# Two-layer graph network: softmax aggregation, then edge-gated attention over 212,500 edges

A Trainium2 kernel in raw Bass, and a series of changes to it. Each change is traced through the code, then its result is given.

The kernel is written per engine, and every cross-engine order is a semaphore count. Layer 0 sums exponentially weighted source features per destination; `chunk_loop` then carries 14 chunks of seven node tiles through transposes, matmuls, layer normalization and the query, key and value product, with `feat`, `ys` and `qkv` in two slots. Layer 1 gathers key and value rows, forms clipped scores with the edge projection, and accumulates exponentially weighted values in `sums1`. A flag read by `irregular` chooses between this grouped path, which sums edges by one-hot matmuls in groups of four tiles, and an edge-by-edge path that keeps node state in DRAM. The sync engine issues the plain loads and stores, the gpsimd engine does index patterns, cross-partition reductions, the row gathers and some copies and additions, and the tensor, scalar and vector engines compute.

## The inputs

The reference program's inputs, by name, type and shape:

~~~text
x: float32 [12500, 96]
src: int32 [212500]
dst: int32 [212500]
edge_attr_96: float32 [212500, 96]
L0_gnn_W: float32 [96, 96]
L0_gnn_b: float32 [96]
L1_gnn_Wq: float32 [96, 96]
L1_gnn_bq: float32 [96]
L1_gnn_Wk: float32 [96, 96]
L1_gnn_bk: float32 [96]
L1_gnn_We: float32 [96, 96]
L1_gnn_be: float32 [96]
L1_gnn_Wv: float32 [96, 96]
L1_gnn_bv: float32 [96]
~~~

## The kernel

This version passes the check below. Parts that the changes do not touch are left out, as marked.

~~~python
from contextlib import ExitStack
import concourse.bass as bass
from concourse import mybir
from concourse.alu_op_type import AluOpType as ALU
FP32 = mybir.dt.float32
I32 = mybir.dt.int32
U16 = mybir.dt.uint16
BF16 = mybir.dt.bfloat16
ACT = mybir.ActivationFunctionType
AX = mybir.AxisListType
DVE_ENGINE = mybir.EngineType.DVE
PE_ENGINE = mybir.EngineType.PE
POOL_ENGINE = mybir.EngineType.Pool
ACT_ENGINE = mybir.EngineType.Activation
SP_ENGINE = mybir.EngineType.SP
P = 128
NODES, EDGES, D, HEADS = 12500, 212500, 96, 8
HD = D // HEADS
NT = -(-NODES // P)
ET = -(-EDGES // P)
G = 4
RING = 4
BODY = G * RING
TURNS = -(-(ET + NT - 1) // BODY)
SCOLS = -(-((TURNS + 1) * BODY) // P)
STEPS = SCOLS * P
W0 = 2 * D
W1 = D + HEADS
C = 7
CHUNKS = NT // C
BLOCKS = 7
BT = NT // BLOCKS
TINY = 1e-37
LIMIT = 64.0
ORDERED_TILES = ET
EPS_MSG, EPS_LN, EPS_Z, CLIP = 1e-7, 1e-5, 1e-6, 5.0
def build(nc, x, ids, dst_last, dst_line, edge_t, w0, wqkv, we, out):
    ctx = ExitStack()
    with ctx:
        def sb(name, shape, dt=FP32):
            return ctx.enter_context(nc.sbuf_tensor(name, shape, dt))
        def ps(name, shape, dt=FP32):
            return ctx.enter_context(nc.psum_tensor(name, shape, dt))
        def sem(name):
            return ctx.enter_context(nc.semaphore(name))
        table0 = nc.dram_tensor("table0", (NT * P, W0), FP32, kind="Internal").ap()
        table1 = nc.dram_tensor("table1", (NT * P, 2 * D), FP32, kind="Internal").ap()
        steps_dram = nc.dram_tensor("steps_dram", (4, STEPS), I32, kind="Internal").ap()
        state0 = nc.dram_tensor("state0", (NT * P, 3 * D), FP32, kind="Internal").ap()
        message = nc.dram_tensor("message", (NT * P, D), FP32, kind="Internal").ap()
        query = nc.dram_tensor("query", (NT * P, D), FP32, kind="Internal").ap()
        key_value = nc.dram_tensor("key_value", (NT * P, 2 * D), FP32, kind="Internal").ap()
        state1 = nc.dram_tensor("state1", (NT * P, W1), FP32, kind="Internal").ap()
        projection = nc.dram_tensor("projection", (P, D), FP32, kind="Internal").ap()
# ... lines 55 to 126 left out
        onehot_flat = onehot[:, :, :, :].rearrange("p a b c -> p (a b c)")
        qkv = [t[:, 0:C * 3 * D].rearrange("p (k c) -> p k c", c=3 * D) for t in (rows_flat, onehot_flat)]
        feat = [t.rearrange("p (k c) -> p k c", c=D)
                for t in (rows_flat[:, C * 3 * D:C * 4 * D], feat1[:, :])]
        quot, done = ([rows_flat[:, (2 * a + b) * C * D:(2 * a + b + 1) * C * D].rearrange("p (k c) -> p k c", c=D)
                       for b in range(2)] for a in range(2))
        banks = ps("banks", [P, 8, 512])
        flat = banks[:, :, :].rearrange("p a b -> p (a b)")
        ps_sum0 = [banks[:, 2 * b:2 * b + 2, :].rearrange("p a (c d) -> p a c d", d=256) for b in range(2)]
        ps_trf = flat[0:D, 6 * 512:6 * 512 + C * P]
        ps_try = flat[0:D, 0:C * P]
        ps_h = banks[:, 2:4, :]
        ps_qkv = [banks[:, 4 + u % 2, 0:3 * D] for u in range(C)]
        ps_e = [banks[:, b, 0:G * D] for b in range(2)]
        ps_q = [banks[:, 2 + b, 0:G * D] for b in range(2)]
        ps_t = banks[:, 4, :].rearrange("p (a b) -> p a b", b=P)
        ps_sum1 = [banks[:, 5 + b, 0:G * W1].rearrange("p (a b) -> p a b", b=W1) for b in range(2)]
        ps_misc = banks[:, 7, :]
        s_last = sem("s_last")
        s_x = [sem(f"s_xin{b}") for b in range(BLOCKS)]
        s_w = sem("s_w")
        s_iota = sem("s_iota")
# ... lines 149 to 246 left out
        def step_values(engine, row, at, top):
            return nc.values_load_multi_w_load_instructions(
                step_tab[row:row + 1, bass.ds(at, G)], engines=[engine], min_val=0, max_val=top,
                skip_runtime_bounds_check_because=why)[1]
        qs_tiles = qs[:, :].rearrange("p (k c) -> p k c", c=D)
        def tiles(t, k, n):
            return t[:, k:k + n, :] if isinstance(k, int) else t[:, bass.ds(k, n), :]
        def chunk_loop(engine, part):
            for c in range(4):
                part(c, c % 2, c // 2, True, c >= 1, c >= 2)
            with engine.Fori(0, (CHUNKS - 4) // 2) as i:
                for b in range(2):
                    part(i * 2 + (4 + b), b, i + 2, True, True, True)
            part(CHUNKS, 0, CHUNKS // 2, False, True, True)
            part(CHUNKS + 1, 1, CHUNKS // 2, False, False, True)
        def irregular(engine, kind):
            engine.wait_ge(s_flag, 1)
            return nc.values_load_multi_w_load_instructions(
                flag[0:1, 0:1], engines=[kind], min_val=0, max_val=1,
                skip_runtime_bounds_check_because="it is 0 or 1")[1][0]
        block = ctx.enter_context(nc.Block())
        @block.sync
        def _(sp):
            sp.dma_start(last_i, dst_last.to_broadcast([P, ET])).then_inc(s_last, 16)
            for b in range(BLOCKS):
                sp.dma_start(xs[:, b * BT:(b + 1) * BT, :], x[:, b * BT:(b + 1) * BT, :]).then_inc(s_x[b], 16)
            sp.dma_start(w0_sb[:, :], w0).then_inc(s_w, 16)
            sp.dma_start(wqkv_sb[:, :], wqkv).then_inc(s_w, 16)
            sp.dma_start(we_sb[:, :], we).then_inc(s_w, 16)
            sp.wait_ge(s_step, 1)
            sp.dma_start(dst_here, dst_line[0:ET * P].rearrange("(p j) -> p j", p=P)).then_inc(s_dst, 16)
            sp.dma_start(dst_next, dst_line[1:ET * P + 1].rearrange("(p j) -> p j", p=P)).then_inc(s_dst, 16)
            for b in range(BLOCKS):
                sp.wait_ge(s_t0, b + 1)
                sp.dma_start(table0.rearrange(parts, p=P)[:, b * BT:(b + 1) * BT],
                             sums0[:, b * BT:(b + 1) * BT]).then_inc(s_t0w[b], 16)
            sp.wait_ge(s_pack, 1)
            sp.dma_start(steps_dram.rearrange("q (j s) -> (q j) s", s=P), pack_i).then_inc(s_tab, 16)
            sp.wait_ge(s_tab, 16)
            sp.dma_start(step_tab[:, :], steps_dram).then_inc(s_tab, 16)
            def edge_by_edge(tables, s_edge, s_loaded, s_done, s_stored, state, new_state, before_tile=None):
                with sp.Fori(0, ORDERED_TILES) as t:
                    sp.dma_start(e_ids, ids[bass.ds(t, 1), :]).then_inc(s_edge, 16)
                    sp.wait_ge(s_edge, t * 16 + 16)
                    sp.nop(nofuse=True)
                    if before_tile:
                        before_tile(t)
                    with sp.Fori(0, P) as u:
# ... lines 295 to 298 left out
                        for to, table, which in tables:
                            sp.dma_start(to, table[bass.ds(rows_of[which], 1), :]).then_inc(s_loaded, 16)
                        sp.wait_ge(s_done, t * P + u + 1)
                        sp.nop(nofuse=True)
                        sp.dma_start(state[bass.ds(dst, 1), :], new_state).then_inc(s_stored, 16)
                        sp.wait_ge(s_stored, t * (16 * P) + u * 16 + 16)
                        sp.nop(nofuse=True)
            with sp.If(irregular(sp, SP_ENGINE)):
                sp.wait_ge(s_add, 1)
                sp.dma_start(state0[:, 0:2 * D].rearrange(nodes, p=P), sums0).then_inc(s_prep, 16)
                sp.dma_start(state0[:, 2 * D:3 * D].rearrange(nodes, p=P), sums0[:, :, 0:D]).then_inc(s_prep, 16)
                sp.wait_ge(s_prep, 32)
                sp.wait_ge(s_msg, 1)
                sp.dma_start(message.rearrange(nodes, p=P), qs_tiles).then_inc(s_prep, 16)
                sp.wait_ge(s_prep, 48)
                edge_by_edge([(e_row[:, 0:D], message, "src"), (e_state, state0, "dst")], s_eids, s_load, s_new,
                             s_store, state0, e_state)
                sp.dma_start(sums0, state0[:, D:3 * D].rearrange(nodes, p=P)).then_inc(s_back, 16)
            with sp.Fori(0, CHUNKS // 2) as i:
                for b in range(2):
                    sp.wait_ge(s_ev, i * (2 * C) + (b + 1) * C)
                    sp.dma_start(table1.rearrange(parts, p=P)[:, bass.ds(i * (2 * C) + b * C, C)],
                                 qkv[b][:, :, D:3 * D]).then_inc(s_kvw[b], 16)
            def load_edges(at, r):
                for u, tile in enumerate(step_values(SP_ENGINE, 3, at, ET - 1)):
                    sp.dma_start(ea[0:D, r, u, :],
                                 edge_t[bass.ds(tile, 1)].rearrange("a c e -> (a c) e")).then_inc(s_ea[r], 16)
            with sp.If(1 - irregular(sp, SP_ENGINE)):
                sp.wait_ge(s_ones, 1)
                for r in range(RING):
                    load_edges(r * G, r)
# ... lines 330 to 334 left out
                    sp.wait_ge(s_ea[r], 16 * G * (TURNS + 1))
            with sp.If(irregular(sp, SP_ENGINE)):
                sp.wait_ge(s_zero, 1)
                sp.wait_ge(s_ones, 1)
                sp.wait_ge(s_qcp, CHUNKS)
                for b in range(2):
                    sp.wait_ge(s_kvw[b], 16 * (CHUNKS // 2))
                sp.dma_start(state1.rearrange(nodes, p=P), sums1).then_inc(s_prep1, 16)
                sp.dma_start(query.rearrange(nodes, p=P), qs_tiles).then_inc(s_prep1, 16)
                sp.dma_start(key_value.rearrange(nodes, p=P), table1.rearrange(parts, p=P)).then_inc(s_prep1, 16)
                sp.wait_ge(s_prep1, 48)
                def project(t):
                    sp.dma_start(ea[0:D, 0, 0, :], edge_t[bass.ds(t, 1)].rearrange("a c e -> (a c) e")).then_inc(s_tin1, 16)
                    sp.wait_ge(s_pcp, t + 1)
                    sp.nop(nofuse=True)
                    sp.dma_start(projection, rows[:, 0, 0, 0:D]).then_inc(s_pst, 16)
                    sp.wait_ge(s_pst, t * 16 + 16)
                    sp.nop(nofuse=True)
                edge_by_edge([(e_row, key_value, "src"), (e_query, query, "dst"), (e_state[:, 0:W1], state1, "dst"),
                              (e_proj, projection, "edge")], s_eids1, s_load1, s_new1, s_store1, state1,
                             e_state[:, 0:W1], project)
                sp.dma_start(sums1, state1.rearrange(nodes, p=P)).then_inc(s_back1, 16)
            with sp.Fori(0, CHUNKS // 2) as i:
                for b in range(2):
                    sp.wait_ge(s_y2, i * 2 + (b + 1))
                    sp.dma_start(out[:, bass.ds(i * (2 * C) + b * C, C)], done[b]).then_inc(s_out[b], 16)
            for b in range(2):
                sp.wait_ge(s_out[b], 16 * (CHUNKS // 2))
        @block.gpsimd
        def _(pool):
            pool.iota(iota_e, pattern=[[1, ET]], base=0, channel_multiplier=0).then_inc(s_iota, 1)
            pool.iota(iota_p, pattern=[[1, P]], base=0, channel_multiplier=0).then_inc(s_iota, 1)
            pool.iota(iota_s, pattern=[[P, SCOLS]], base=0, channel_multiplier=1).then_inc(s_iota, 1)
            pool.wait_ge(s_iota, 3)
            pool.memset(xt[D:D + 1, :, :], 1.0).then_inc(s_iota, 1)
            pool.wait_ge(s_iota, 4)
            pool.memset(ident[:, :], 1.0).then_inc(s_iota, 1)
            pool.wait_ge(s_iota, 5)
            pool.affine_select(out=ident[:, :], in_=ident[:, :], compare_op=ALU.is_equal, fill=0.0,
# ... lines 374 to 379 left out
            pool.wait_ge(s_gm, 1)
            pool.partition_all_reduce(gmax[:, 1:2], gmax[:, 0:1], P, bass.bass_isa.ReduceOp.max).then_inc(s_gall, 1)
            pool.wait_ge(s_bad, 1)
            pool.partition_all_reduce(bad[:, 2:3], bad[:, 1:2], P, bass.bass_isa.ReduceOp.max).then_inc(s_ball, 1)
            for b in range(BLOCKS):
                pool.wait_ge(s_t0w[b], 16)
# ... lines 386 to 420 left out
            def residual(c, b):
                pool.wait_ge(s_out1, c + 1)
                pool.nop(nofuse=True)
                if not isinstance(c, int):
                    pool.wait_ge(s_y2, c - 1)
                    pool.nop(nofuse=True)
                pool.tensor_tensor(ys[:, b], quot[b], tiles(xs, c * C, C), ALU.add).then_inc(s_y1, 1)
            for b in range(2):
                residual(b, b)
# ... lines 430 to 433 left out
        def _(pe):
            pe.wait_ge(s_iota, 6)
            for c in range(2 * SCOLS // 4 + 1):
                if c < 2 * SCOLS // 4:
                    pe.wait_ge(s_tin, 1 + (4 * c >= SCOLS))
                    if c:
                        pe.wait_ge(s_tcp, c)
                    for u in range(4):
                        n = 4 * c + u
# ... lines 443 to 445 left out
                else:
                    pe.wait_ge(s_tcp, c)
                    nc.tensor.transpose(ps_misc[0:4 * SCOLS, 0:P], pack[:, :, :].rearrange("p q j -> p (q j)"),
                                        ident[:, :]).then_inc(s_tps, 1)
            with pe.If(1 - irregular(pe, PE_ENGINE)):
                with pe.Fori(0, TURNS) as i:
                    for r in range(RING):
                        pe.wait_ge(s_hot, i * RING + (r + 1))
                        pe.wait_ge(s_rows[r], i * (16 * G) + 16 * G)
                        for u in range(G):
                            last = nc.tensor.matmul(ps_sum0[r % 2][:, u // 2, u % 2, 0:W0], onehot[:, r, u, :],
                                                    rows[:, r, u, :], start=True, stop=True)
                        last.then_inc(s_sum, 1)
            def products(c, b, half, enters, norms, leaves):
                if leaves:
                    pe.wait_ge(s_x1, c - 1)
                    for u in range(C):
                        last = nc.tensor.transpose(ps_try[:, u * P:(u + 1) * P], ys[:, b, u, :], ident[:, :])
                    last.then_inc(s_ytr, 1)
                if enters:
                    pe.wait_ge(s_feat, c + 1)
                    for u in range(C):
                        last = nc.tensor.transpose(ps_trf[:, u * P:(u + 1) * P], feat[b][:, u, :], ident[:, :])
                    last.then_inc(s_ftr, 1)
                if leaves:
                    pe.wait_ge(s_yt, c - 1)
                    for u in range(C):
                        if u >= 2:
                            pe.wait_ge(s_ev, (c - 2) * C + (u - 1))
                        nc.tensor.matmul(ps_qkv[u], xt[:, 1, u * P:(u + 1) * P], wqkv_sb[:, :],
                                         start=True, stop=True).then_inc(s_qkv, 1)
                if enters:
                    pe.wait_ge(s_ft, c + 1)
                    if norms:
                        pe.wait_ge(s_y, c)
                    for u in range(C):
                        last = nc.tensor.matmul(ps_h[:, u // 4, (u % 4) * D:(u % 4 + 1) * D],
                                                xt[:, 0, u * P:(u + 1) * P], w0_sb[:, :], start=True, stop=True)
                    last.then_inc(s_h, 1)
            pe.wait_ge(s_wq, 1)
            chunk_loop(pe, products)
            def scores_ahead(at, r, n, turn):
                pe.wait_ge(s_hot1, n)
                for u in range(G):
                    last = nc.tensor.transpose(ps_t[:, u, :], onehot[:, r, u, :], ident[:, :])
                last.then_inc(s_tr, 1)
                pe.wait_ge(s_ea[r], turn)
                for u in range(G):
                    last = nc.tensor.matmul(ps_e[r % 2][:, u * D:(u + 1) * D], ea[:, r, u, :], we_sb[:, :],
                                            start=True, stop=True)
                last.then_inc(s_eu, 1)
                offs = step_values(PE_ENGINE, 2, at, (NT - 1) * D)
                pe.wait_ge(s_trc, n)
                for u in range(G):
                    last = nc.tensor.matmul(ps_q[r % 2][:, u * D:(u + 1) * D], onehot_t[:, r % 2, u, :],
                                            qs[:, bass.ds(offs[u], D)], start=True, stop=True)
                last.then_inc(s_qe, 1)
            def sum_values(r, n):
                pe.wait_ge(s_vals, n)
                for u in range(G):
                    last = nc.tensor.matmul(ps_sum1[r % 2][:, u, :], onehot[:, r, u, :], vals[:, r % 2, u, :],
                                            start=True, stop=True)
                last.then_inc(s_sum1, 1)
            pe.wait_ge(s_tab, 32)
            pe.wait_ge(s_ones, 1)
            pe.wait_ge(s_ev, NT)
            pe.wait_ge(s_qcp, CHUNKS)
            with pe.If(1 - irregular(pe, PE_ENGINE)):
                scores_ahead(0, 0, 1, 16 * G)
# ... lines 515 to 524 left out
            with pe.If(irregular(pe, PE_ENGINE)):
                with pe.Fori(0, ORDERED_TILES) as t:
                    pe.wait_ge(s_tin1, t * 16 + 16)
                    nc.tensor.matmul(ps_e[0][:, 0:D], ea[:, 0, 0, :], we_sb[:, :], start=True,
                                     stop=True).then_inc(s_proj, 1)
        @block.scalar
        def _(act):
            for b in range(BLOCKS):
                act.wait_ge(s_x[b], 16)
                nc.scalar.activation(sums0[:, b * BT:(b + 1) * BT, D:W0], xs[:, b * BT:(b + 1) * BT],
                                     ACT.Relu).then_inc(s_relu, 1)
            act.wait_ge(s_gneg, 1)
            for b in range(BLOCKS):
                act.wait_ge(s_relu, b + 1)
                nc.scalar.activation(sums0[:, b * BT:(b + 1) * BT, 0:D], sums0[:, b * BT:(b + 1) * BT, D:W0],
                                     ACT.Exp, bias=gmax[:, 2:3]).then_inc(s_exp0, 1)
            def chunk(c, b, half, enters, norms, leaves):
                if leaves:
                    act.wait_ge(s_ytr, c - 1)
                    nc.scalar.copy(xt[0:D, 1, :], ps_try).then_inc(s_yt, 1)
                if enters:
                    act.wait_ge(s_ftr, c + 1)
                    nc.scalar.copy(xt[0:D, 0, :], ps_trf).then_inc(s_ft, 1)
                if leaves and (not isinstance(c, int) or c >= 4):
                    act.wait_ge(s_kvw[b], (half - 1) * 16)
                    act.wait_ge(s_qcp, c - 3)
                for u in range(C):
                    if leaves:
                        act.wait_ge(s_qkv, (c - 2) * C + (u + 1))
                        nc.scalar.copy(qkv[b][:, u, :], ps_qkv[u]).then_inc(s_ev, 1)
                    if norms and u == 3:
                        act.wait_ge(s_var, c)
                        nc.scalar.activation(std[:, :], mv[:, :, 1], ACT.Sqrt).then_inc(s_std, 1)
            chunk_loop(act, chunk)
            def copy_onehot(b, n):
                act.wait_ge(s_tr, n)
                nc.scalar.copy(onehot_t[:, b, :, :], ps_t[:, :, :]).then_inc(s_trc, 1)
            with act.If(1 - irregular(act, ACT_ENGINE)):
                copy_onehot(0, 1)
                with act.Fori(0, TURNS) as i:
                    for r in range(RING):
                        copy_onehot((r + 1) % 2, i * RING + (r + 2))
                        act.wait_ge(s_clip, i * RING + (r + 1))
                        nc.scalar.activation(vals[:, r % 2, :, D:W1], score[:, :, :], ACT.Exp).then_inc(s_exp1, 1)
            with act.If(irregular(act, ACT_ENGINE)):
                with act.Fori(0, ORDERED_TILES) as t:
                    act.wait_ge(s_proj, t + 1)
                    nc.scalar.copy(rows[:, 0, 0, 0:D], ps_e[0][:, 0:D]).then_inc(s_pcp, 1)
                    with act.Fori(0, P) as u:
                        act.wait_ge(s_clip1, t * P + u + 1)
                        nc.scalar.activation(e_prod[:, 0:HEADS], e_prod[:, 0:HEADS], ACT.Exp).then_inc(s_eexp1, 1)
            def norm(c, b, half):
                act.wait_ge(s_var1, c + 1)
                nc.scalar.activation(std[:, :], mv[:, :, 1], ACT.Sqrt).then_inc(s_std1, 1)
                if half is not None:
                    act.wait_ge(s_out[b], half * 16)
                act.wait_ge(s_scale1, c + 1)
                for u in range(C):
                    last = nc.scalar.activation(done[b][:, u, :], ys[:, b, u, :], ACT.Identity,
                                                bias=scale[:, b, u, 1:2], scale=scale[:, b, u, 0:1])
                last.then_inc(s_y2, 1)
# ... lines 586 to 591 left out
        def _(dve):
            chain = [0]
            def link(ins):
                chain[0] += 1
                ins.then_inc(s_dve, 1)
                dve.wait_ge(s_dve, chain[0])
            V = nc.vector
# ... lines 599 to 607 left out
            def count_ended(j):
                link(V.tensor_scalar(hit, end_step, stepf[:, j:j + 1], None, ALU.is_lt, ALU.add,
                                     accum_out=cnt[:, j:j + 1]))
# ... lines 611 to 660 left out
            def fill_slot(at, r, s):
                V.tensor_copy(idx[:, r, :], src_t[:, bass.ds(at, G)] if not isinstance(at, int) else src_t[:, at:at + G]
                              ).then_inc(s, 1)
            def make_onehot(at, r, u, n, s):
                rel = rel_t[:, bass.ds(at, n)] if not isinstance(at, int) else rel_t[:, at:at + n]
                ins = V.tensor_tensor(onehot[:, r, u:u + n, :], iota_n[:, :].unsqueeze(1).to_broadcast([P, n, P]),
                                      rel.unsqueeze(2).to_broadcast([P, n, P]), ALU.is_equal)
                if s is not None:
                    ins.then_inc(s, 1)
# ... lines 670 to 692 left out
            with dve.If(irregular(dve, DVE_ENGINE)):
                V.tensor_scalar(qs_tiles, xs[:, :, :], 0.0, EPS_MSG, ALU.max, ALU.add).then_inc(s_msg, 1)
                top, weight, weighted = (e_state[:, k * D:(k + 1) * D] for k in range(3))
                m = e_row[:, 0:D]
                with dve.Fori(0, ORDERED_TILES * P) as n:
                    dve.wait_ge(s_load, n * 32 + 32)
                    V.tensor_tensor(e_prod, top, m, ALU.max).then_inc(s_one, 1)
                    dve.wait_ge(s_one, n * 4 + 1)
                    V.tensor_tensor(e_diff[:, 0:D], top, e_prod, ALU.subtract).then_inc(s_one, 1)
                    V.tensor_tensor(e_diff[:, D:2 * D], m, e_prod, ALU.subtract).then_inc(s_diff, 1)
                    dve.wait_ge(s_one, n * 4 + 2)
                    V.tensor_copy(top, e_prod)
                    dve.wait_ge(s_eexp, n + 1)
                    V.tensor_tensor(weight, weight, e_diff[:, 0:D], ALU.mult)
                    V.tensor_tensor(weighted, weighted, e_diff[:, 0:D], ALU.mult)
                    V.tensor_tensor(m, m, e_diff[:, D:2 * D], ALU.mult).then_inc(s_one, 1)
                    dve.wait_ge(s_one, n * 4 + 3)
                    V.tensor_tensor(weight, weight, e_diff[:, D:2 * D], ALU.add).then_inc(s_one, 1)
                    V.tensor_tensor(weighted, weighted, m, ALU.add).then_inc(s_new, 1)
                    dve.wait_ge(s_one, n * 4 + 4)
                dve.wait_ge(s_back, 16)
            def statistics(b, c, s_in, s_bn, s_ag, s_var):
                def stats():
                    dve.wait_ge(s_in, c)
                    for u in range(C):
                        last = V.bn_stats(bn[:, u, :], ys[:, b, u, :])
                    last.then_inc(s_bn, 1)
                def aggregate():
                    dve.wait_ge(s_bn, c)
                    dve.nop(nofuse=True)
                    for u in range(C):
                        last = V.bn_aggr(mv[:, u, :], bn[:, u, :])
                    last.then_inc(s_ag, 1)
                def variance():
                    dve.wait_ge(s_ag, c)
                    V.tensor_scalar(mv[:, :, 1], mv[:, :, 1], EPS_LN, None, ALU.add).then_inc(s_var, 1)
                return stats, aggregate, variance
            def scales(b, c, s_std, s_rec, s_scale):
                dve.wait_ge(s_std, c)
                V.reciprocal(scale[:, b, :, 0], std[:, :]).then_inc(s_rec, 1)
                dve.wait_ge(s_rec, c)
                V.scalar_tensor_tensor(out=scale[:, b, :, 1], in0=mv[:, :, 0], scalar=-1.0, in1=scale[:, b, :, 0],
                                       op0=ALU.mult, op1=ALU.mult).then_inc(s_scale, 1)
            def nothing():
                pass
            def chunk(c, b, half, enters, norms, leaves):
                if enters:
                    f = feat[b]
                    n = c * 3
                    t = tiles(sums0, c * C, C)
                    V.tensor_scalar(f, t[:, :, 0:D], TINY, None, ALU.max).then_inc(s_fch, 1)
                    dve.wait_ge(s_fch, n + 1)
                    V.reciprocal(f, f).then_inc(s_fch, 1)
                    dve.wait_ge(s_fch, n + 2)
                    V.tensor_tensor(f, f, t[:, :, D:W0], ALU.mult).then_inc(s_fch, 1)
                    dve.wait_ge(s_fch, n + 3)
                    V.tensor_tensor(f, f, tiles(xs, c * C, C), ALU.add).then_inc(s_feat, 1)
                if norms:
                    dve.wait_ge(s_h, c)
                    if not isinstance(c, int) or c > 2:
                        dve.wait_ge(s_xcp, c - 2)
                        dve.wait_ge(s_ytr, c - 2)
                    for lo, hi in ((0, 4), (4, C)):
                        last = V.tensor_tensor(ys[:, 1 - b, lo:hi, :], tiles(xs, (c - 1) * C + lo, hi - lo),
                                               ps_h[:, lo // 4, 0:(hi - lo) * D].rearrange("p (a b) -> p a b", b=D),
                                               ALU.add)
                    last.then_inc(s_y, 1)
                    for step in statistics(1 - b, c, s_y, s_bn, s_ag, s_var):
                        step()
                    scales(1 - b, c, s_std, s_rec, s_scale)
                    dve.wait_ge(s_scale, c)
                    for u in range(C):
                        y = ys[:, 1 - b, u, :]
                        last = V.tensor_scalar(y, y, scale[:, 1 - b, u, 0:1], scale[:, 1 - b, u, 1:2],
                                               ALU.mult, ALU.add)
                    last.then_inc(s_x1, 1)
            chunk_loop(dve, chunk)
            V.memset(zr[:, :, :, :], 0.0).then_inc(s_add1, 1)
            dve.wait_ge(s_zero, 1)
            def add_sums(at, r, n, done):
                offs = step_values(DVE_ENGINE, 1, at, (NT - 1) * W1)
                def add(u):
                    if u == 0:
                        dve.wait_ge(s_sum1, n)
                    dve.wait_ge(s_add1, done + (u + 1))
                    acc = sums[:, bass.ds(offs[u], W1)]
                    V.tensor_tensor(acc, acc, ps_sum1[r % 2][:, u, :], ALU.add).then_inc(s_add1, 1)
                return add
            def group(at, r, n, turn, before, mid):
# ... lines 782 to 784 left out
                V.tensor_tensor(prod[:, :, :], rows[:, r, :, 0:D], ps_q[r % 2].rearrange("p (a b) -> p a b", b=D),
                                ALU.mult).then_inc(s_mid, 1)
                add(0)
                dve.wait_ge(s_mid, mid + 1)
                V.tensor_tensor(prod[:, :, :], prod[:, :, :], ps_e[r % 2].rearrange("p (a b) -> p a b", b=D),
                                ALU.mult).then_inc(s_mid, 1)
                add(1)
                dve.wait_ge(s_mid, mid + 2)
                V.tensor_reduce(score[:, :, :], prod[:, :, :].rearrange("p a (h d) -> p (a h) d", d=HD), AX.X,
                                ALU.add).then_inc(s_mid, 1)
                add(2)
                dve.wait_ge(s_mid, mid + 3)
# ... lines 797 to 799 left out
                dve.wait_ge(s_exp1, n)
                V.tensor_tensor(vals[:, r % 2, :, 0:D].rearrange("p a (h d) -> p a h d", d=HD),
                                rows[:, r, :, D:2 * D].rearrange("p a (h d) -> p a h d", d=HD),
                                vals[:, r % 2, :, D:W1].unsqueeze(3).to_broadcast([P, G, HEADS, HD]),
                                ALU.mult).then_inc(s_vals, 1)
                fill_slot(at + BODY, r, s_slot1)
            with dve.If(1 - irregular(dve, DVE_ENGINE)):
                for r in range(RING):
                    fill_slot(r * G, r, s_slot1)
                dve.wait_ge(s_kvw[1], 16 * (CHUNKS // 2))
                dve.wait_ge(s_qcp, CHUNKS)
                for r in range(2):
                    make_onehot(r * G, r, 0, G, s_hot1)
                for r in range(RING):
                    group(r * G, r, r + 1, 16 * G, add_sums((r - 1) * G, r - 1, r, (r - 1) * G) if r else None, 3 * r)
                with dve.Fori(1, TURNS) as i:
                    for r in range(RING):
                        group(i * BODY + r * G, r, i * RING + (r + 1), i * (16 * G) + 16 * G,
                              add_sums(i * BODY + (r - 1) * G, (r - 1) % RING, i * RING + r, i * BODY + (r - 1) * G),
                              i * (3 * RING) + 3 * r)
# ... lines 820 to 823 left out
            with dve.If(irregular(dve, DVE_ENGINE)):
                e_score = e_prod[:, 0:HEADS]
                weight = e_state[:, D:W1]
                with dve.Fori(0, ORDERED_TILES * P) as n:
                    dve.wait_ge(s_load1, n * 64 + 64)
                    V.tensor_tensor(e_query, e_query, e_row[:, 0:D], ALU.mult).then_inc(s_one1, 1)
                    dve.wait_ge(s_one1, n * 5 + 1)
                    V.tensor_tensor(e_query, e_query, e_proj, ALU.mult).then_inc(s_one1, 1)
                    dve.wait_ge(s_one1, n * 5 + 2)
                    V.tensor_reduce(e_score, e_query.rearrange("p (h d) -> p h d", d=HD), AX.X, ALU.add).then_inc(s_one1, 1)
                    dve.wait_ge(s_one1, n * 5 + 3)
                    V.tensor_scalar(e_score, e_score, -CLIP, CLIP, ALU.max, ALU.min).then_inc(s_clip1, 1)
                    dve.wait_ge(s_eexp1, n + 1)
                    V.tensor_tensor(e_row[:, D:2 * D].rearrange("p (h d) -> p h d", d=HD),
                                    e_row[:, D:2 * D].rearrange("p (h d) -> p h d", d=HD),
                                    e_score.unsqueeze(2).to_broadcast([1, HEADS, HD]), ALU.mult).then_inc(s_one1, 1)
                    V.tensor_tensor(weight, weight, e_score, ALU.add).then_inc(s_one1, 1)
                    dve.wait_ge(s_one1, n * 5 + 5)
                    V.tensor_tensor(e_state[:, 0:D], e_state[:, 0:D], e_row[:, D:2 * D], ALU.add).then_inc(s_new1, 1)
                dve.wait_ge(s_back1, 16)
            def end_chunk(c, b, half, enters, norms, leaves):
                stats = aggregate = variance = nothing
                if norms:
                    stats, aggregate, variance = statistics(1 - b, c, s_y1, s_bn1, s_ag1, s_var1)
                if enters:
                    t = tiles(sums1, c * C, C)
                    n = c * 2
                    V.tensor_scalar(zr[:, b], t[:, :, D:W1], EPS_Z, None, ALU.add).then_inc(s_zch, 1)
                stats()
                if enters:
# ... lines 854 to 865 left out
def kernel(x, src, dst, edge_attr_96, L0_gnn_W, L0_gnn_b, L1_gnn_Wq, L1_gnn_bq, L1_gnn_Wk, L1_gnn_bk,
# ... lines 867 to 889 left out
    aps = [nc.dram_tensor(k, v.shape, mybir.dt.from_np(v.dtype), kind="ExternalInput").ap()
           for k, v in arrays.items()]
    out = nc.dram_tensor("out", (P, NT, D), FP32, kind="ExternalOutput").ap()
# ... lines 893 to 896 left out
~~~

## The check

Each version is built for the chip and then run in the instruction-level simulator with its race detector on. The run must end, and the outputs must be finite and agree with the reference within bounds. A version can fail by a data race (a PSUM bank conflict among them), a semaphore race, a deadlock, NaN or inf, wrong values, a read of memory that it has not written, or a refusal by the build. The simulator fills memory that was never written with NaN and refuses most reads of bytes that still belong to an earlier tile.

## Change 1, to the kernel above

~~~diff
--- before.py
+++ after.py
@@ -741,12 +741,7 @@
                     n = c * 3
                     t = tiles(sums0, c * C, C)
                     V.tensor_scalar(f, t[:, :, 0:D], TINY, None, ALU.max).then_inc(s_fch, 1)
-                    dve.wait_ge(s_fch, n + 1)
-                    V.reciprocal(f, f).then_inc(s_fch, 1)
-                    dve.wait_ge(s_fch, n + 2)
-                    V.tensor_tensor(f, f, t[:, :, D:W0], ALU.mult).then_inc(s_fch, 1)
-                    dve.wait_ge(s_fch, n + 3)
-                    V.tensor_tensor(f, f, tiles(xs, c * C, C), ALU.add).then_inc(s_feat, 1)
+                stats = aggregate = variance = nothing
                 if norms:
                     dve.wait_ge(s_h, c)
                     if not isinstance(c, int) or c > 2:
@@ -757,18 +752,26 @@
                                                ps_h[:, lo // 4, 0:(hi - lo) * D].rearrange("p (a b) -> p a b", b=D),
                                                ALU.add)
                     last.then_inc(s_y, 1)
-                    for step in statistics(1 - b, c, s_y, s_bn, s_ag, s_var):
-                        step()
+                    stats, aggregate, variance = statistics(1 - b, c, s_y, s_bn, s_ag, s_var)
+                if enters:
+                    dve.wait_ge(s_fch, n + 1)
+                    V.reciprocal(f, f).then_inc(s_fch, 1)
+                stats()
+                if enters:
+                    dve.wait_ge(s_fch, n + 2)
+                    V.tensor_tensor(f, f, t[:, :, D:W0], ALU.mult).then_inc(s_fch, 1)
+                aggregate()
+                if enters:
+                    dve.wait_ge(s_fch, n + 3)
+                    V.tensor_tensor(f, f, tiles(xs, c * C, C), ALU.add).then_inc(s_feat, 1)
+                variance()
+                if norms:
                     scales(1 - b, c, s_std, s_rec, s_scale)
-                    dve.wait_ge(s_scale, c)
-                    for u in range(C):
-                        y = ys[:, 1 - b, u, :]
-                        last = V.tensor_scalar(y, y, scale[:, 1 - b, u, 0:1], scale[:, 1 - b, u, 1:2],
-                                               ALU.mult, ALU.add)
-                    last.then_inc(s_x1, 1)
             chunk_loop(dve, chunk)
             V.memset(zr[:, :, :, :], 0.0).then_inc(s_add1, 1)
             dve.wait_ge(s_zero, 1)
+            dve.wait_ge(s_kvw[1], 16 * (CHUNKS // 2))
+            dve.wait_ge(s_qcp, CHUNKS)
             def add_sums(at, r, n, done):
                 offs = step_values(DVE_ENGINE, 1, at, (NT - 1) * W1)
                 def add(u):
~~~

The change interleaves the feature steps with the normalization steps in the vector engine's `chunk`, drops its final scale-and-shift of `ys`, and adds waits on `s_kvw[1]` and `s_qcp` after the loop. Two things are to be checked: whether the `s_fch` waits still order every update of `feat[b]`, and whether `ys` is still normalized and `s_x1` incremented once per chunk.

With `n = c * 3`, the `tensor_scalar`, the `reciprocal` and the multiply on `f` each add 1 to `s_fch`. The waits for n + 1, n + 2 and n + 3 stand before the reciprocal, the multiply and the add. Every update of `feat[b]` therefore follows the previous one, and `s_feat` still counts once per entering chunk.

The deleted loop scaled `ys` and ended in `last.then_inc(s_x1, 1)`. It gave 14 counts, for c = 1 to 14, against the tensor engine's `pe.wait_ge(s_x1, c - 1)`, which asks for 1 to 14. Nothing takes its place, so at c = 2 the tensor engine stops at its first statement, with `s_x1` at 0.

`s_ytr` then stays 0, and the scalar engine stops at c = 2 on `act.wait_ge(s_ytr, c - 1)` with `s_std` at 1. The vector engine still finds `s_h` at 2, brings `s_var` to 2 and stops in `scales` on `s_std` at 2. `ys` is also left unnormalized, but no transpose of it is reached.

Verdict: it deadlocks.

Result: the version deadlocked.

~~~text
DeadlockException: Deadlock detected!
simulate(): machine quiescent with 55 timeline(s) still parked — deadlock:
  core 0 I-1137: parked on DeviceAcquire { device: Engine { engine: PE, component: WAIT_STAGE }, role: OTHER, parts: DeviceParts { mask: 65535, mode: 0 } }
  core 0 I-1137: parked on SemWait { wait: SyncWait { sync_type: semaphore, id: 179, ant_name: Some("s_x1"), wait_mode: sem_ge_imm, wait_value: Some(1), wait_reg: None }, receive_overhead_ns: 29 }
  core 0 I-1138: parked on DeviceAcquire { device: Engine { engine: PE, component: WAIT_STAGE }, role: OTHER, parts: DeviceParts { mask: 65535, mode: 0 } }
  core 0 I-1139: parked on DeviceAcquire { device: Engine { engine: PE, component: WAIT_STAGE }, role: OTHER, parts: DeviceParts { mask: 65535, mode: 0 } }
[cut]
~~~

## Change 2, to the kernel above

~~~diff
--- before.py
+++ after.py
@@ -555,6 +555,17 @@
                     if norms and u == 3:
                         act.wait_ge(s_var, c)
                         nc.scalar.activation(std[:, :], mv[:, :, 1], ACT.Sqrt).then_inc(s_std, 1)
+                if norms:
+                    act.wait_ge(s_scale, c)
+                    for u in range(C):
+                        y = ys[:, 1 - b, u, :]
+                        last = nc.scalar.activation(y, y, ACT.Identity, bias=scale[:, 1 - b, u, 1:2],
+                                                    scale=scale[:, 1 - b, u, 0:1])
+                    last.then_inc(s_x1, 1)
+            with act.If(irregular(act, ACT_ENGINE)):
+                with act.Fori(0, ORDERED_TILES * P) as n:
+                    act.wait_ge(s_diff, n + 1)
+                    nc.scalar.activation(e_diff, e_diff, ACT.Exp).then_inc(s_eexp, 1)
             chunk_loop(act, chunk)
             def copy_onehot(b, n):
                 act.wait_ge(s_tr, n)
@@ -760,12 +771,6 @@
                     for step in statistics(1 - b, c, s_y, s_bn, s_ag, s_var):
                         step()
                     scales(1 - b, c, s_std, s_rec, s_scale)
-                    dve.wait_ge(s_scale, c)
-                    for u in range(C):
-                        y = ys[:, 1 - b, u, :]
-                        last = V.tensor_scalar(y, y, scale[:, 1 - b, u, 0:1], scale[:, 1 - b, u, 1:2],
-                                               ALU.mult, ALU.add)
-                    last.then_inc(s_x1, 1)
             chunk_loop(dve, chunk)
             V.memset(zr[:, :, :, :], 0.0).then_inc(s_add1, 1)
             dve.wait_ge(s_zero, 1)
~~~

The change moves the scale-and-shift of `ys` from the vector engine to the scalar engine and adds an edge-by-edge `Exp` loop on the scalar engine for the irregular case. Two things are to be checked: whether `ys` and `scale` stay unmodified by the vector engine until the scalar engine has used them, and whether the waits on `s_scale`, `s_x1` and `s_ytr` form no cycle.

In iteration c the vector engine fills `ys[:, 1 - b]`, and `s_scale` reaches c with the last write of `scale[:, 1 - b]`. The seven activations start behind `act.wait_ge(s_scale, c)`; the counts from `s_bn` to `s_rec` put `bn_stats` before them. The vector engine returns to these slots in iteration c + 2, where `dve.wait_ge(s_ytr, c - 2)` asks for c. The tensor engine gives that count only after `s_x1` at c, set by the last activation of a queue that is strict FIFO by the Trainium skill's page "PSUM — Partial Sum Buffer". Both slots stay intact.

`s_x1` gets 14 counts, for c = 1 to 14, and the tensor engine asks for 1 to 14. In iteration c the scalar engine's `s_ytr` wait rests on its own `s_x1` of iteration c - 1. `s_var` at c rests on `s_h` at c, from tensor iteration c - 1, and `s_scale` at c on the `s_std` just issued. No wait looks forward. In the irregular case each trip pairs one `s_diff` with one `s_eexp`.

Verdict: it passes the check.

Result: the version passed the check.

## Change 3, to the kernel above

~~~diff
--- before.py
+++ after.py
@@ -278,7 +278,7 @@
             sp.dma_start(dst_next, dst_line[1:ET * P + 1].rearrange("(p j) -> p j", p=P)).then_inc(s_dst, 16)
             for b in range(BLOCKS):
                 sp.wait_ge(s_t0, b + 1)
-                sp.dma_start(table0.rearrange(parts, p=P)[:, b * BT:(b + 1) * BT],
+                sp.dma_start(table0[b * BT * P:(b + 1) * BT * P].rearrange(nodes, p=P),
                              sums0[:, b * BT:(b + 1) * BT]).then_inc(s_t0w[b], 16)
             sp.wait_ge(s_pack, 1)
             sp.dma_start(steps_dram.rearrange("q (j s) -> (q j) s", s=P), pack_i).then_inc(s_tab, 16)
@@ -317,7 +317,7 @@
             with sp.Fori(0, CHUNKS // 2) as i:
                 for b in range(2):
                     sp.wait_ge(s_ev, i * (2 * C) + (b + 1) * C)
-                    sp.dma_start(table1.rearrange(parts, p=P)[:, bass.ds(i * (2 * C) + b * C, C)],
+                    sp.dma_start(table1[bass.ds(i * (2 * C * P) + b * C * P, C * P)].rearrange(nodes, p=P),
                                  qkv[b][:, :, D:3 * D]).then_inc(s_kvw[b], 16)
             def load_edges(at, r):
                 for u, tile in enumerate(step_values(SP_ENGINE, 3, at, ET - 1)):
@@ -341,8 +341,7 @@
                     sp.wait_ge(s_kvw[b], 16 * (CHUNKS // 2))
                 sp.dma_start(state1.rearrange(nodes, p=P), sums1).then_inc(s_prep1, 16)
                 sp.dma_start(query.rearrange(nodes, p=P), qs_tiles).then_inc(s_prep1, 16)
-                sp.dma_start(key_value.rearrange(nodes, p=P), table1.rearrange(parts, p=P)).then_inc(s_prep1, 16)
-                sp.wait_ge(s_prep1, 48)
+                sp.wait_ge(s_prep1, 32)
                 def project(t):
                     sp.dma_start(ea[0:D, 0, 0, :], edge_t[bass.ds(t, 1)].rearrange("a c e -> (a c) e")).then_inc(s_tin1, 16)
                     sp.wait_ge(s_pcp, t + 1)
~~~

The change writes `table0` and `table1` through the `nodes` arrangement over contiguous row ranges instead of `parts`, and removes the copy from `table1` to `key_value`. Two things are to be checked: whether the row indices that `fill_slot` copies from `src_t` match the new row order of both tables, and whether `key_value` holds written data wherever `edge_by_edge` reads it.

The copy into `key_value.rearrange(nodes, p=P)` from `table1.rearrange(parts, p=P)` shows that the two views put the same partition p and tile k on different rows. Their definitions are left out; the contiguous ranges of whole tiles in the diff fit k × 128 + p under `nodes`, which leaves p × 98 + k for `parts`. Both table writes now use contiguous ranges with `nodes`, so block b of `table0` fills rows 1792b to 1792b + 1791.

`fill_slot` still copies `src_t` into `idx`, and the diff leaves `src_t` in the `parts` order. Partition 1 of tile 0 is looked up at row 98 but now lies at row 1, and row 98 holds partition 98 of tile 0. The gathers for `table0` and `table1` therefore fetch other nodes' rows. They are written and finite, so the sums of both layers are taken over wrong sources.

`key_value` loses its only copy, and `s_prep1` at 32 matches the two stores left. `edge_by_edge` would read it unwritten, a second fault, but only under `sp.If(irregular(sp, SP_ENGINE))`. The grouped path does not touch it and already meets the wrong rows in layer 0.

Verdict: it gives wrong values.

Result: the version gave wrong values.

~~~text
output 0 (12500, 96): relative error 4.738e-01 (under 2e-2 is asked for); farthest at (12313, 26): -0.40397945046424866 for 2.8860228061676025
~~~
